# First-pass statistics reworked: GpSimd folds half of each chunk for the mean and a quarter for the squared maximum, with a new engine split, PSUM layout and Vector order

A Trainium2 kernel in raw Bass, reviewed for correctness before it was run.

## The reference

~~~python
import numpy as np
import jax
import jax.numpy as jnp
def _softmax(x, axis=-1):
    return jax.nn.softmax(x, axis=axis)
def _gelu(x):
    return jax.nn.gelu(x, approximate=True)
def _silu(x):
    return jax.nn.silu(x)
def _sigmoid(x):
    return jax.nn.sigmoid(x)
def _layernorm(x, axis=-1, eps=1e-5):
    m = jnp.mean(x, axis=axis, keepdims=True)
    v = jnp.var(x, axis=axis, keepdims=True)
    return (x - m) / jnp.sqrt(v + eps)
def _scatter_add(tgt, idx, src, axis=0):
    return tgt.at[idx].add(src)
def _segment_sum(src, seg, n):
    return jax.ops.segment_sum(src, seg, n)
kernel_name = 'mk_conv_preact_d1_conv_nchw64_bc1bca'
def setup_inputs(seed: int = 0):
    np.random.seed(seed)
    _w = jnp.asarray
    def _rec_inputs():
        import jax
        import jax.numpy as jnp
        _gk = jax.random.key(seed)
        x = -7.109e-05 + 0.9999 * jax.random.normal(jax.random.fold_in(_gk, 1), (16, 64, 256, 256), jnp.float32)
        return x
    x = _rec_inputs()
    def _L0_conv_setup():
        import jax, jax.numpy as jnp
        import numpy as np
        EPS = 1e-08
        QMAX = 127.0
        def _act_quant(x):
            xc = jnp.clip(x, -8.0, 8.0)
            s = jnp.maximum(jnp.max(jnp.abs(jax.lax.stop_gradient(xc))), EPS) / QMAX
            x_int = jnp.clip(jnp.round(xc / s), -QMAX, QMAX)
            return xc + jax.lax.stop_gradient(x_int * s - xc)
        def _weight_quant(w):
            s = jnp.maximum(jnp.mean(jnp.abs(w), axis=(1, 2, 3), keepdims=True), EPS)
            w_q = jnp.clip(jnp.round(w / s), -1.0, 1.0)
            return w + jax.lax.stop_gradient(w_q * s - w)
        key = jax.random.key(seed)
        k1, k2 = jax.random.split(key)
        x = jax.random.normal(k1, (16, 64, 256, 256), dtype=jnp.float32)
        w = jax.random.normal(k2, (64, 64, 1, 1), dtype=jnp.float32) * np.sqrt(2.0 / 64.0)
        return {'x': x, 'weight': w}
    _L0_conv_all = _L0_conv_setup()
    _L0_conv_in = {k: v for k, v in _L0_conv_all.items() if k in ('weight', )}
    del _L0_conv_all
    return {
        "x": x,
        "L0_conv_weight": _L0_conv_in["weight"],
    }
def reference(x, L0_conv_weight):
    import jax
    import jax.numpy as jnp
    def _L0_conv_ref(x, weight):
        import jax, jax.numpy as jnp
        import numpy as np
        EPS = 1e-08
        QMAX = 127.0
        def _act_quant(x):
            xc = jnp.clip(x, -8.0, 8.0)
            s = jnp.maximum(jnp.max(jnp.abs(jax.lax.stop_gradient(xc))), EPS) / QMAX
            x_int = jnp.clip(jnp.round(xc / s), -QMAX, QMAX)
            return xc + jax.lax.stop_gradient(x_int * s - xc)
        def _weight_quant(w):
            s = jnp.maximum(jnp.mean(jnp.abs(w), axis=(1, 2, 3), keepdims=True), EPS)
            w_q = jnp.clip(jnp.round(w / s), -1.0, 1.0)
            return w + jax.lax.stop_gradient(w_q * s - w)
        xq = _act_quant(x)
        wq = _weight_quant(weight)
        return jax.lax.conv_general_dilated(xq, wq, window_strides=(1, 1), padding=((0, 0), (0, 0)), lhs_dilation=(1, 1), rhs_dilation=(1, 1), dimension_numbers=('NCHW', 'OIHW', 'NCHW'), feature_group_count=1)
    def _gn(v, G=32, eps=1e-5):
        B_, C_, H_, W_ = v.shape
        g = v.reshape(B_, G, C_ // G, H_, W_)
        m = jnp.mean(g, axis=(2, 3, 4), keepdims=True)
        s = jnp.var(g, axis=(2, 3, 4), keepdims=True)
        return ((g - m) / jnp.sqrt(s + eps)).reshape(v.shape)
    def _ln_c(v, eps=1e-6):
        m = jnp.mean(v, axis=1, keepdims=True)
        s = jnp.var(v, axis=1, keepdims=True)
        return (v - m) / jnp.sqrt(s + eps)
    def _ln_t(v, eps=1e-5):
        m = jnp.mean(v, axis=-1, keepdims=True)
        s = jnp.var(v, axis=-1, keepdims=True)
        return (v - m) / jnp.sqrt(s + eps)
    def _to_tokens(v):
        B_, C_, H_, W_ = v.shape
        return v.reshape(B_, C_, H_ * W_).transpose(0, 2, 1)
    def _from_tokens(t, like):
        B_, C_, H_, W_ = like.shape
        return t.transpose(0, 2, 1).reshape(B_, C_, H_, W_)
    x = x + _L0_conv_ref(_gn(x), L0_conv_weight)
    return x
_drawn_inputs = setup_inputs
def setup_inputs(seed=0):
    import zlib
    import numpy as np
    out = dict(_drawn_inputs(seed))
    spreads = {}
    factors = {}
    for name, (base, spread) in spreads.items():
        noise = np.random.default_rng([zlib.crc32(name.encode()), seed]).standard_normal(out[name].shape)
        drawn = base * np.exp(spread * noise) if base else spread * noise
        out[name] = jnp.asarray(drawn.astype(out[name].dtype))
    for name, factor in factors.items():
        out[name] = (out[name] * factor).astype(out[name].dtype)
    return out
~~~

## The kernel before

This version passed the check below.

~~~python
from contextlib import ExitStack
import concourse.bass as bass
from concourse import mybir
ALU = mybir.AluOpType
ACT = mybir.ActivationFunctionType
AX_X = mybir.AxisListType.X
F32 = mybir.dt.float32
BF16 = mybir.dt.bfloat16
P = 128
COLS = 4096
HALF = COLS // 2
KEPT = 4
RING1 = 7
RING2 = 8
SLOTS = RING1 + KEPT
TURN = 2 * RING1
PRE = 8
BANK = 512
GROUPS_NORM = 32
GN_EPS = 1e-5
QUANT_EPS = 1e-8
QMAX = 127.0
CLIP = 8.0
ROUND = 1.5 * 2**23
SUM_PE = 5 * BANK
SUM_DVE = BANK
SUM_ACT = COLS - SUM_PE - SUM_DVE
def preact_quant_conv_kernel(nc: bass.Bass, x: bass.AP, weight: bass.AP, out: bass.AP):
    B, C, H, W = x.shape
    PIX = H * W
    CO = weight.shape[0]
    assert CO == C and 2 * C == P
    group_size = C // GROUPS_NORM * PIX
    TILES = B
    TC = C * PIX // (P * COLS)
    CHUNKS = TILES * TC
    N1 = CHUNKS - TC
    REST = TC - KEPT
    USES = REST + N1
    TURNS = (N1 - PRE) // TURN
    SHIFT = (-(USES - RING1)) % RING1
    EARLY = SLOTS + KEPT
    GC = P // (group_size // COLS)
    BLOCK1 = P // GC
    BLOCK2 = BLOCK1 // TC
    OWN = P // TC
    assert GC == 4 and BLOCK1 == 32 and BLOCK2 == 4 and OWN == GC * BLOCK2
    assert PRE + TURNS * TURN == N1 and TURNS * HALF == KEPT * COLS
    assert TC < EARLY <= 2 * TC and TC == RING2 and REST <= RING1
    flat = x.rearrange("b c h w -> (b c h w)")
    x_chunks = flat.rearrange("(k p f) -> k p f", p=P, f=COLS)
    x_rows = flat.rearrange("(t p c f) -> t c p f", p=P, c=TC, f=COLS)
    out_rows = out.rearrange("b c h w -> (b c h w)").rearrange("(t p c f) -> t c p f", p=P, c=TC, f=COLS)
    w_rows = weight.rearrange("o i a b -> o (i a b)")
    with ExitStack() as ctx:
        def sb(name, shape, dt=F32):
            return ctx.enter_context(nc.sbuf_tensor(name, shape, dt))
        def sem(name):
            return ctx.enter_context(nc.semaphore(name))
        ring = sb("ring", [P, SLOTS, COLS])
        halves = ring[:, :, :].rearrange("p s (h f) -> p (s h) f", h=2)
        levels = sb("levels", [P, 2, HALF])
        ints = sb("ints", [P, 2, HALF], BF16)
        kept_squares = levels[:, 0, :]
        act_junk = [ints[:, 0, b * 1024:(b + 1) * 1024] for b in range(2)]
        dve_junk = [ints[:, 1, b * SUM_DVE:(b + 1) * SUM_DVE] for b in range(2)]
        pair_junk = ints[:, 1, :]
        act_sums = sb("act_sums", [P, 2])
        dve_sums = sb("dve_sums", [P, 2])
        first_sums = sb("first_sums", [P, TC])
        first_sum = sb("first_sum", [P, 1])
        first_sq_sums = sb("first_sq_sums", [P, REST + TURNS])
        first_sq_maxs = sb("first_sq_maxs", [P, REST + TURNS])
        group_stats = sb("group_stats", [P, 2, N1 + 1])
        square_sums = sb("square_sums", [P, N1 + 1])
        square_maxs = sb("square_maxs", [P, N1 + 1])
        largest = sb("largest", [P, 1])
        peak = sb("peak", [1, 2])
        amax = sb("amax", [P, 8])
        row_stats = sb("row_stats", [P, 2, TILES])
        act_affine = sb("act_affine", [P, 2, TILES])
        tile_affine = sb("tile_affine", [P, 2, 2, 1])
        out_scale = sb("out_scale", [P, 1])
        w_small = sb("w_small", [P, 4])
        w_lhsT = sb("w_lhsT", [P, P], BF16)
        ident = sb("ident", [P, P])
        neg_mean1 = sb("neg_mean1", [P, P])
        neg_mean2 = sb("neg_mean2", [P, P])
        pick = sb("pick", [P, P])
        ones_row = sb("ones_row", [1, P])
        own_chunk = sb("own_chunk", [P, TC])
        bench, taken = levels[:, 1, :], [0]
        def small(cols):
            taken[0] += cols
            assert taken[0] <= HALF
            return bench[:, taken[0] - cols:taken[0]]
        w_dup = small(C)
        w_below = small(C)
        w_half = small(C // 2).bitcast(BF16)
        w_tern = small(P // 2).bitcast(BF16)
        ident_bf = small(P // 2).bitcast(BF16)
        in_block1 = small(P // BLOCK1)
        in_block2 = small(P // BLOCK2)
        heads1 = small(P // BLOCK1)
        parity = small(2)
        var_eps = small(N1 + 1)
        std = small(N1 + 1)
        work = small(2 * (N1 + 1)).rearrange("p (s n) -> p s n", s=2)
        by_row = small(2 * N1).rearrange("p (s t k) -> p s t k", s=2, k=TC)
        product = ctx.enter_context(nc.psum_tensor("product", [P, 2, HALF], F32))
        banks = product[:, :, :].rearrange("p h (b n) -> p (h b) n", n=BANK)
        parts_ps = [banks[:, b, 0:SUM_DVE] for b in range(2)]
        means_ps = [banks[:, 2 + b, 0:1] for b in range(2)]
        w_ps = banks[:, 4, 0:P]
        picked_ps = banks[:, 4, 0:2 * (N1 + 1)]
        first_mean_ps = banks[:, 5, 0:1]
        var_ps = banks[:, 5, 0:N1 + 1]
        row_ps = banks[0:1, 6, 0:P]
        peak_ps = banks[:, 7, 0:1]
        w_loaded = sem("w_loaded")
        filled = sem("filled")
        masked = sem("masked")
        masks_ready = sem("masks_ready")
        ident_ready = sem("ident_ready")
        matrices_ready = sem("matrices_ready")
        w_tern_ready = sem("w_tern_ready")
        w_transposed = sem("w_transposed")
        w_lhsT_ready = sem("w_lhsT_ready")
        kept_loaded = [sem(f"kept_loaded{c}") for c in range(KEPT)]
        first_summed = sem("first_summed")
        first_mean_made = sem("first_mean_made")
        first_mean_kept = sem("first_mean_kept")
        kept_squared = sem("kept_squared")
        first_merged = sem("first_merged")
        grouped = [sem(f"grouped{s}") for s in range(RING1)]
        act_summed = sem("act_summed")
        dve_summed = sem("dve_summed")
        part_made = sem("part_made")
        mean_made = sem("mean_made")
        mean_kept = sem("mean_kept")
        squared = sem("squared")
        maxed = sem("maxed")
        var_made = sem("var_made")
        var_kept = sem("var_kept")
        std_guess = sem("std_guess")
        rows_maxed = sem("rows_maxed")
        row_turned = sem("row_turned")
        picked = sem("picked")
        peak_kept = sem("peak_kept")
        peak_spread = sem("peak_spread")
        amax_guess = sem("amax_guess")
        quant_ready = sem("quant_ready")
        vec_step = sem("vec_step")
        loaded = [sem(f"loaded{s}") for s in range(SLOTS)]
        tile_affine_set = sem("tile_affine_set")
        scaled = sem("scaled")
        round_done = sem("round_done")
        clip_done = sem("clip_done")
        multiplied = sem("multiplied")
        combined = sem("combined")
        kept_stored = [sem(f"kept_stored{c}") for c in range(KEPT)]
        stored = [sem(f"stored{s}") for s in range(SLOTS)]
        def slot1(i):
            return (i + SHIFT) % RING1
        def loads1(i, t):
            first = [k for k in range(RING1) if slot1(k) == slot1(i)][0]
            return t * (16 * TURN // RING1) + 16 * ((i - first) // RING1 + 1)
        def slot2(t, c):
            if isinstance(t, int) and t * TC + c < EARLY:
                m = t * TC + c
                return RING1 + m if m < KEPT else m - KEPT
            return (c - EARLY + 2 * TC) % RING2
        def uses2(t, c):
            if isinstance(t, int) and t * TC + c < EARLY:
                return 1
            return t + ((c - EARLY) // RING2 + 2)
        block = ctx.enter_context(nc.Block())
        @block.sync
        def _(sp):
            for c in range(KEPT):
                sp.dma_start(ring[:, RING1 + c, :], x_rows[0, c]).then_inc(kept_loaded[c], 16)
            for i in range(REST):
                sp.dma_start(ring[:, slot1(i), :], x_rows[0, KEPT + i]).then_inc(grouped[slot1(i)], 16)
            def load1(g, t):
                i = REST + g
                if i >= RING1:
                    sp.wait_ge(maxed, t * TURN + (i - RING1 + 1))
                sp.dma_start(ring[:, slot1(i), :], x_chunks[t * TURN + (TC + g)]).then_inc(grouped[slot1(i)], 16)
            for g in range(PRE):
                load1(g, 0)
            with sp.Fori(0, TURNS) as t:
                for g in range(PRE, PRE + TURN):
                    load1(g, t)
            def load2(t, c):
                s = slot2(t, c)
                m = t * TC + c
                if isinstance(t, int) and m < SLOTS:
                    sp.wait_ge(maxed, USES - SLOTS + m + 1)
                elif isinstance(t, int) and m < EARLY:
                    sp.wait_ge(kept_stored[m - SLOTS], 16)
                else:
                    sp.wait_ge(stored[s], 16 * (uses2(t, c) - 1))
                sp.dma_start(ring[:, s, :], x_rows[t, c]).then_inc(loaded[s], 16)
            for c in range(KEPT, TC):
                load2(0, c)
            for c in range(TC):
                load2(1, c)
            with sp.Fori(2, TILES) as t:
                for c in range(TC):
                    load2(t, c)
            for c in range(KEPT):
                sp.wait_ge(kept_stored[c], 16)
            for s in range(SLOTS):
                last = max(m for m in range(KEPT, CHUNKS) if slot2(m // TC, m % TC) == s)
                sp.wait_ge(stored[s], 16 * uses2(last // TC, last % TC))
        @block.gpsimd
        def _(pool):
            pool.memset(own_chunk[:, :], 1.0).then_inc(filled, 1)
            pool.memset(in_block1, 1.0).then_inc(filled, 1)
            pool.memset(in_block2, 1.0).then_inc(filled, 1)
            pool.memset(heads1, 0.0).then_inc(filled, 1)
            pool.memset(ident[:, :], 0.0).then_inc(filled, 1)
            pool.memset(ident_bf, 0.0).then_inc(filled, 1)
            pool.wait_ge(filled, 6)
            for m, width, n in ((ident[:, :], 1, P), (ident_bf, 1, P), (heads1, BLOCK1, P // BLOCK1)):
                pool.affine_select(out=m, in_=m, compare_op=ALU.not_equal, fill=1.0, base=0,
                                   pattern=[[-width, n]], channel_multiplier=1).then_inc(ident_ready, 1)
            tables = [(own_chunk[:, :], OWN), (in_block1, BLOCK1), (in_block2, BLOCK2)]
            for table, width in tables:
                pool.affine_select(out=table, in_=table, compare_op=ALU.is_ge, fill=0.0, base=0,
                                   pattern=[[-width, P // width]], channel_multiplier=1).then_inc(masked, 1)
            pool.wait_ge(masked, 3)
            for table, width in tables:
                pool.affine_select(out=table, in_=table, compare_op=ALU.is_ge, fill=0.0, base=width - 1,
                                   pattern=[[width, P // width]], channel_multiplier=-1).then_inc(masks_ready, 1)
        @block.scalar
        def _(act):
            for h in range(2):
                act.dma_start(w_dup[h:P:2, :], w_rows).then_inc(w_loaded, 16)
            def sums(g, t):
                i = REST + g
                act.wait_ge(grouped[slot1(i)], loads1(i, t))
                nc.scalar.activation(act_junk[g % 2][:, 0:SUM_ACT], ring[:, slot1(i), COLS - SUM_ACT:COLS], ACT.Copy,
                                     accum_out=act_sums[:, g % 2:g % 2 + 1]).then_inc(act_summed, 1)
            def squares(g, t):
                k = t * TURN + g
                chunk = ring[:, slot1(REST + g), :]
                act.wait_ge(mean_kept, k + 1)
                nc.scalar.activation(chunk, chunk, ACT.Square, bias=group_stats[:, 0, bass.ds(k, 1)],
                                     accum_out=square_sums[:, bass.ds(k, 1)]).then_inc(squared, 1)
            def squares_of_rest(i):
                chunk = ring[:, slot1(i), :]
                act.wait_ge(first_mean_kept, 1)
                nc.scalar.activation(chunk, chunk, ACT.Square, bias=group_stats[:, 0, N1:N1 + 1],
                                     accum_out=first_sq_sums[:, i:i + 1]).then_inc(squared, 1)
            def squares_of_kept(t):
                nc.scalar.activation(kept_squares, halves[:, bass.ds(t + 2 * RING1, 1), :], ACT.Square,
                                     bias=group_stats[:, 0, N1:N1 + 1],
                                     accum_out=first_sq_sums[:, bass.ds(t + REST, 1)]).then_inc(kept_squared, 1)
            def turn(t, last=False):
                for g in range(PRE, PRE + TURN):
                    if not (last and g + 1 == PRE + TURN):
                        sums(g + 1, t)
                    squares(g, t)
                    if g == PRE + 1:
                        squares_of_kept(t)
            for i in range(REST):
                squares_of_rest(i)
                if i == 1:
                    sums(0, 0)
            for g in range(PRE):
                sums(g + 1, 0)
                squares(g, 0)
            with act.Fori(0, TURNS - 1) as t:
                turn(t)
            turn(TURNS - 1, last=True)
            act.wait_ge(var_kept, 1)
            nc.scalar.activation(std, var_eps, ACT.Sqrt).then_inc(std_guess, 1)
            act.wait_ge(peak_spread, 1)
            nc.scalar.activation(amax[:, 0:1], peak_ps, ACT.Sqrt).then_inc(amax_guess, 1)
            act.wait_ge(quant_ready, 1)
            def store(t, c):
                s = slot2(t, c)
                done = kept_stored[c] if isinstance(t, int) and t == 0 and c < KEPT else stored[s]
                act.wait_ge(combined, t * (2 * TC) + 2 * (c + 1))
                act.dma_start(out_rows[t, c], ring[:, s, :]).then_inc(done, 16)
            def row_tile(t):
                for c in range(TC):
                    a = c // (TC // 2)
                    if c % (TC // 2) == 0:
                        nc.scalar.activation(tile_affine[:, a, :, :], act_affine[:, :, bass.ds(t, 1)],
                                             ACT.Copy).then_inc(tile_affine_set, 1)
                        act.wait_ge(tile_affine_set, t * 2 + (a + 1))
                    s = slot2(t, c)
                    if isinstance(t, int) and t == 0 and c < KEPT:
                        act.wait_ge(kept_loaded[c], 16)
                    else:
                        act.wait_ge(loaded[s], 16 * uses2(t, c))
                    for h in range(2):
                        if not (isinstance(t, int) and t == 0 and c == 0):
                            act.wait_ge(round_done, t * (2 * TC) + (2 * c + h - 1))
                        nc.scalar.activation(levels[:, h, :], halves[:, 2 * s + h, :], ACT.Identity,
                                             bias=tile_affine[:, a, 1, :],
                                             scale=tile_affine[:, a, 0, :]).then_inc(scaled, 1)
                    if c > 0:
                        store(t, c - 1)
                    elif not (isinstance(t, int) and t == 0):
                        store(t - 1, TC - 1)
            row_tile(0)
            row_tile(1)
            with act.Fori(2, TILES) as t:
                row_tile(t)
            store(TILES - 1, TC - 1)
        @block.vector
        def _(dve):
            steps = [0]
            def then(instruction):
                steps[0] += 1
                instruction.then_inc(vec_step, 1)
                dve.wait_ge(vec_step, steps[0])
            nc.vector.memset(ones_row[:, :], 1.0).then_inc(matrices_ready, 1)
            dve.wait_ge(ident_ready, 3)
            nc.vector.tensor_scalar(pick[:, :].rearrange("p (k j e) -> p k j e", k=TC, j=GC),
                                    heads1.rearrange("p (k j e) -> p k j e", k=1, e=1)
                                    .broadcast_to([P, TC, GC, BLOCK2]),
                                    1.0, None, ALU.mult).then_inc(matrices_ready, 1)
            then(nc.vector.tensor_reduce(parity, ident[:, :].rearrange("p (i h) -> p h i", h=2), AX_X, ALU.add))
            dve.wait_ge(masks_ready, 3)
            for m, table, width in ((neg_mean1, in_block1, BLOCK1), (neg_mean2, in_block2, BLOCK2)):
                nc.vector.tensor_scalar(m[:, :].rearrange("p (q e) -> p q e", e=width),
                                        table.rearrange("p (q e) -> p q e", e=1).broadcast_to([P, P // width, width]),
                                        -1.0 / group_size, None, ALU.mult).then_inc(matrices_ready, 1)
            dve.wait_ge(w_loaded, 32)
            then(nc.vector.tensor_reduce(w_small[:, 0:1], w_dup, AX_X, ALU.add, apply_absolute_value=True))
            then(nc.vector.tensor_scalar(w_small[:, 1:2], w_small[:, 0:1], 1.0 / C, QUANT_EPS, ALU.mult, ALU.max))
            then(nc.vector.tensor_scalar(w_small[:, 2:3], w_small[:, 1:2], 0.5, None, ALU.mult))
            then(nc.vector.tensor_scalar(w_small[:, 3:4], w_small[:, 1:2], -0.5, None, ALU.mult))
            then(nc.vector.tensor_scalar(w_below, w_dup, w_small[:, 3:4], None, ALU.is_lt))
            then(nc.vector.scalar_tensor_tensor(w_half, w_dup, w_small[:, 2:3], w_below, ALU.is_gt, ALU.subtract))
            nc.vector.tensor_tensor(w_tern.rearrange("p (i h) -> p i h", h=2),
                                    w_half.rearrange("p (i h) -> p i h", h=1).broadcast_to([P, C, 2]),
                                    parity.rearrange("p (i h) -> p i h", i=1).broadcast_to([P, C, 2]),
                                    ALU.mult).then_inc(w_tern_ready, 1)
            dve.wait_ge(w_transposed, 1)
            nc.vector.tensor_copy(w_lhsT[:, :], w_ps).then_inc(w_lhsT_ready, 1)
            for c in range(TC):
                if c < KEPT:
                    s = RING1 + c
                    dve.wait_ge(kept_loaded[c], 16)
                else:
                    s = slot1(c - KEPT)
                    dve.wait_ge(grouped[s], loads1(c - KEPT, 0))
                then(nc.vector.scalar_tensor_tensor(pair_junk, halves[:, 2 * s, :], 0.0, halves[:, 2 * s + 1, :],
                                                    ALU.add, ALU.add, accum_out=first_sums[:, c:c + 1]))
            nc.vector.tensor_reduce(first_sum[:, :], first_sums[:, :], AX_X, ALU.add).then_inc(first_summed, 1)
            dve.wait_ge(first_mean_made, 1)
            nc.vector.tensor_copy(group_stats[:, 0, N1:N1 + 1], first_mean_ps).then_inc(first_mean_kept, 1)
            def sums(g, t):
                dve.wait_ge(part_made, t * TURN + (g + 1))
                nc.vector.scalar_tensor_tensor(dve_junk[g % 2], parts_ps[g % 2], -float(group_size // BLOCK1),
                                               ring[:, slot1(REST + g), SUM_PE:SUM_PE + SUM_DVE], ALU.mult, ALU.add,
                                               accum_out=dve_sums[:, g % 2:g % 2 + 1]).then_inc(dve_summed, 1)
            def keep_mean(g, t):
                k = t * TURN + g
                dve.wait_ge(mean_made, k + 1)
                nc.vector.tensor_copy(group_stats[:, 0, bass.ds(k, 1)], means_ps[g % 2]).then_inc(mean_kept, 1)
            def maxima(g, t):
                k = t * TURN + g
                dve.wait_ge(squared, k + (REST + 1))
                nc.vector.tensor_reduce(square_maxs[:, bass.ds(k, 1)], ring[:, slot1(REST + g), :], AX_X,
                                        ALU.max).then_inc(maxed, 1)
            def maxima_of_rest(i):
                dve.wait_ge(squared, i + 1)
                nc.vector.tensor_reduce(first_sq_maxs[:, i:i + 1], ring[:, slot1(i), :], AX_X,
                                        ALU.max).then_inc(maxed, 1)
            def maxima_of_kept(t):
                dve.wait_ge(kept_squared, t + 1)
                return nc.vector.tensor_reduce(first_sq_maxs[:, bass.ds(t + REST, 1)], kept_squares, AX_X, ALU.max)
            def merge_first():
                nc.vector.tensor_reduce(square_sums[:, N1:N1 + 1], first_sq_sums[:, :], AX_X,
                                        ALU.add).then_inc(first_merged, 1)
                then(nc.vector.tensor_reduce(square_maxs[:, N1:N1 + 1], first_sq_maxs[:, :], AX_X, ALU.max))
            def turn(t, last=False):
                for g in range(PRE, PRE + TURN):
                    if not (last and g + 2 >= PRE + TURN):
                        sums(g + 2, t)
                    if not (last and g + 1 >= PRE + TURN):
                        keep_mean(g + 1, t)
                    else:
                        dve.wait_ge(var_made, 1)
                        nc.vector.tensor_scalar(var_eps, var_ps, -1.0, GN_EPS,
                                                ALU.mult, ALU.add).then_inc(var_kept, 1)
                    maxima(g, t)
                    if g == PRE + 1:
                        if last:
                            then(maxima_of_kept(t))
                            merge_first()
                        else:
                            maxima_of_kept(t)
            maxima_of_rest(0)
            sums(0, 0)
            maxima_of_rest(1)
            sums(1, 0)
            maxima_of_rest(2)
            keep_mean(0, 0)
            maxima_of_rest(3)
            for g in range(PRE):
                sums(g + 2, 0)
                keep_mean(g + 1, 0)
                maxima(g, 0)
            with dve.Fori(0, TURNS - 1) as t:
                turn(t)
            turn(TURNS - 1, last=True)
            half_rstd = group_stats[:, 1, :]
            dve.wait_ge(std_guess, 1)
            then(nc.vector.reciprocal(work[:, 0, :], std))
            then(nc.vector.tensor_tensor(work[:, 1, :], work[:, 0, :], var_eps, ALU.mult))
            then(nc.vector.tensor_tensor(work[:, 0, :], work[:, 1, :], std, ALU.add))
            then(nc.vector.reciprocal(half_rstd, work[:, 0, :]))
            dve.wait_ge(maxed, USES)
            then(nc.vector.tensor_tensor(work[:, 0, :], square_maxs[:, :], half_rstd, ALU.mult))
            then(nc.vector.tensor_tensor(work[:, 1, :], work[:, 0, :], half_rstd, ALU.mult))
            nc.vector.tensor_reduce(largest[:, :], work[:, 1, :], AX_X, ALU.max).then_inc(rows_maxed, 1)
            dve.wait_ge(row_turned, 1)
            then(nc.vector.tensor_reduce(peak[:, 0:1], row_ps, AX_X, ALU.max))
            then(nc.vector.tensor_scalar(peak[:, 0:1], peak[:, 0:1], 4.0, CLIP * CLIP, ALU.mult, ALU.min))
            nc.vector.tensor_scalar(peak[:, 1:2], peak[:, 0:1], QUANT_EPS * QUANT_EPS, None,
                                    ALU.max).then_inc(peak_kept, 1)
            own = own_chunk[:, :].rearrange("p (t k) -> p t k", t=1).broadcast_to([P, TILES - 1, TC])
            dve.wait_ge(picked, 1)
            for i in range(2):
                at = picked_ps[:, i * (N1 + 1):i * (N1 + 1) + N1].rearrange("p (t k) -> p t k", k=TC)
                then(nc.vector.tensor_tensor(by_row[:, i, :, :], at, own, ALU.mult))
            then(nc.vector.tensor_reduce(row_stats[:, :, 1:TILES], by_row, AX_X, ALU.add))
            then(nc.vector.tensor_copy(row_stats[:, :, 0:1], group_stats[:, :, N1:N1 + 1]))
            dve.wait_ge(amax_guess, 1)
            then(nc.vector.reciprocal(amax[:, 1:2], amax[:, 0:1]))
            then(nc.vector.tensor_tensor(amax[:, 2:3], amax[:, 1:2], peak_ps, ALU.mult))
            then(nc.vector.tensor_tensor(amax[:, 3:4], amax[:, 2:3], amax[:, 0:1], ALU.add))
            then(nc.vector.reciprocal(amax[:, 4:5], amax[:, 3:4]))
            then(nc.vector.tensor_scalar(amax[:, 5:6], amax[:, 4:5], 4.0 * QMAX, None, ALU.mult))
            then(nc.vector.tensor_scalar(act_affine[:, 0, :], row_stats[:, 1, :], amax[:, 5:6], None, ALU.mult))
            then(nc.vector.tensor_tensor(act_affine[:, 1, :], act_affine[:, 0, :], row_stats[:, 0, :], ALU.mult))
            nc.vector.tensor_scalar(out_scale[:, :], amax[:, 3:4], 0.5 / QMAX, w_small[:, 1:2],
                                    ALU.mult, ALU.mult).then_inc(quant_ready, 1)
            dve.wait_ge(quant_ready, 1)
            def quantise(h, u):
                dve.wait_ge(scaled, u + 1)
                nc.vector.tensor_scalar(ints[:, h, :], levels[:, h, :], ROUND, -ROUND,
                                        ALU.add, ALU.add).then_inc(round_done, 1)
                dve.wait_ge(round_done, u + 1)
                nc.vector.tensor_scalar(ints[:, h, :], ints[:, h, :], QMAX, -QMAX,
                                        ALU.min, ALU.max).then_inc(clip_done, 1)
            def combine(s, h, u):
                dve.wait_ge(multiplied, u + 1)
                part = halves[:, 2 * s + h, :]
                nc.vector.scalar_tensor_tensor(part, product[:, h, :], out_scale[:, :], part,
                                               ALU.mult, ALU.add).then_inc(combined, 1)
            quantise(0, 0)
            def row_tile(t, last=False):
                for c in range(TC):
                    for h in range(2):
                        u = t * (2 * TC) + (2 * c + h)
                        if not (last and c + 1 == TC and h == 1):
                            quantise(1 - h, u + 1)
                        combine(slot2(t, c), h, u)
            row_tile(0)
            row_tile(1)
            with dve.Fori(2, TILES - 1) as t:
                row_tile(t)
            row_tile(TILES - 1, last=True)
        @block.tensor
        def _(pe):
            pe.wait_ge(matrices_ready, 4)
            pe.wait_ge(w_tern_ready, 1)
            pe.matmul(w_ps, w_tern, ident_bf, start=True, stop=True).then_inc(w_transposed, 1)
            def part(g, t):
                i = REST + g
                pe.wait_ge(grouped[slot1(i)], loads1(i, t))
                for n in range(SUM_PE // BANK):
                    mm = pe.matmul(parts_ps[g % 2], neg_mean1[:, :], ring[:, slot1(i), n * BANK:(n + 1) * BANK],
                                   start=(n == 0), stop=(n + 1 == SUM_PE // BANK))
                mm.then_inc(part_made, 1)
            def mean(g, t):
                pe.wait_ge(dve_summed, t * TURN + (g + 1))
                pe.matmul(means_ps[g % 2], neg_mean1[:, :], dve_sums[:, g % 2:g % 2 + 1], start=True, stop=False)
                pe.wait_ge(act_summed, t * TURN + (g + 1))
                pe.matmul(means_ps[g % 2], neg_mean1[:, :], act_sums[:, g % 2:g % 2 + 1],
                          start=False, stop=True).then_inc(mean_made, 1)
            def turn(t, last=False):
                for g in range(PRE, PRE + TURN):
                    mean(g, t)
                    if not (last and g + 2 >= PRE + TURN):
                        part(g + 2, t)
            pe.wait_ge(first_summed, 1)
            pe.matmul(first_mean_ps, neg_mean2[:, :], first_sum[:, :], start=True, stop=True).then_inc(first_mean_made, 1)
            part(0, 0)
            part(1, 0)
            for g in range(PRE):
                mean(g, 0)
                part(g + 2, 0)
            with pe.Fori(0, TURNS - 1) as t:
                turn(t)
            turn(TURNS - 1, last=True)
            pe.wait_ge(first_merged, 1)
            pe.matmul(var_ps[:, N1:N1 + 1], neg_mean2[:, :], square_sums[:, N1:N1 + 1], start=True, stop=True)
            pe.wait_ge(squared, USES)
            pe.matmul(var_ps[:, 0:N1], neg_mean1[:, :], square_sums[:, 0:N1], start=True, stop=True).then_inc(var_made, 1)
            pe.wait_ge(rows_maxed, 1)
            pe.matmul(row_ps, largest[:, :], ident[:, :], start=True, stop=True).then_inc(row_turned, 1)
            pe.matmul(picked_ps, pick[:, :], group_stats[:, :, :].rearrange("p s n -> p (s n)"),
                      start=True, stop=True).then_inc(picked, 1)
            pe.wait_ge(peak_kept, 1)
            pe.matmul(peak_ps, ones_row[:, :], peak[:, 1:2], start=True, stop=True).then_inc(peak_spread, 1)
            pe.wait_ge(w_lhsT_ready, 1)
            pe.wait_ge(quant_ready, 1)
            def row_tile(t):
                for c in range(TC):
                    for h in range(2):
                        u = t * (2 * TC) + (2 * c + h)
                        pe.wait_ge(clip_done, u + 1)
                        if not (isinstance(t, int) and t == 0 and c == 0):
                            pe.wait_ge(combined, u - 1)
                        for n in range(HALF // BANK):
                            mm = pe.matmul(product[:, h, n * BANK:(n + 1) * BANK], w_lhsT[:, :],
                                           ints[:, h, n * BANK:(n + 1) * BANK], start=True, stop=True)
                        mm.then_inc(multiplied, 1)
            row_tile(0)
            with pe.Fori(1, TILES) as t:
                row_tile(t)
_INS = ['x', 'L0_conv_weight']
_OUTS = [((16, 64, 256, 256), 'float32')]
def kernel(**inputs):
    import numpy as _np
    import concourse.bacc as _bacc
    from concourse import mybir as _mybir
    from concourse.bass_utils import run_bass_kernel_spmd as _run
    nc = _bacc.Bacc("TRN2", target_bir_lowering=False, num_devices=1)
    arrays, args = {}, []
    for name in _INS:
        a = _np.ascontiguousarray(inputs[name])
        arrays[f"in_{name}_dram"] = a
        args.append(nc.dram_tensor(f"in_{name}_dram", a.shape, _mybir.dt.from_np(a.dtype), kind="ExternalInput").ap())
    for i, (shape, dtype) in enumerate(_OUTS):
        dt = _mybir.dt.from_np(_np.dtype(dtype))
        args.append(nc.dram_tensor(f"out_{i}_dram", shape, dt, kind="ExternalOutput").ap())
    preact_quant_conv_kernel(nc, *args)
    r = _run(nc, [arrays], core_ids=[0])
    return r.results[0]["out_0_dram"]
~~~

## The change

The first pass needs each chunk's group mean, centred sum of squares and squared maximum. The change takes the partial sum off ScalarE. TensorE now reduces the first 2048 columns into a 1024-wide PSUM pair of banks, GpSimd adds the other two quarters into a 1024-wide fp32 buffer, and one VectorE instruction combines and accumulates both. GpSimd also folds the last quarter of the squares into the third by maximum, so VectorE reduces 3072 columns instead of 4096, and VectorE's maxima run one chunk later to hide the extra hop.

~~~diff
--- before.py
+++ after.py
@@ -21,11 +21,10 @@
 QUANT_EPS = 1e-8
 QMAX = 127.0
 CLIP = 8.0
 ROUND = 1.5 * 2**23
-SUM_PE = 5 * BANK
-SUM_DVE = BANK
-SUM_ACT = COLS - SUM_PE - SUM_DVE
+SUM_PE = COLS // 2
+FOLD = COLS // 4
 def preact_quant_conv_kernel(nc: bass.Bass, x: bass.AP, weight: bass.AP, out: bass.AP):
     B, C, H, W = x.shape
     PIX = H * W
     CO = weight.shape[0]
@@ -61,12 +60,10 @@
         halves = ring[:, :, :].rearrange("p s (h f) -> p (s h) f", h=2)
         levels = sb("levels", [P, 2, HALF])
         ints = sb("ints", [P, 2, HALF], BF16)
         kept_squares = levels[:, 0, :]
-        act_junk = [ints[:, 0, b * 1024:(b + 1) * 1024] for b in range(2)]
-        dve_junk = [ints[:, 1, b * SUM_DVE:(b + 1) * SUM_DVE] for b in range(2)]
+        folded_x = [ints[:, b, :].bitcast(F32) for b in range(2)]
         pair_junk = ints[:, 1, :]
-        act_sums = sb("act_sums", [P, 2])
         dve_sums = sb("dve_sums", [P, 2])
         first_sums = sb("first_sums", [P, TC])
         first_sum = sb("first_sum", [P, 1])
         first_sq_sums = sb("first_sq_sums", [P, REST + TURNS])
@@ -108,16 +105,16 @@
         work = small(2 * (N1 + 1)).rearrange("p (s n) -> p s n", s=2)
         by_row = small(2 * N1).rearrange("p (s t k) -> p s t k", s=2, k=TC)
         product = ctx.enter_context(nc.psum_tensor("product", [P, 2, HALF], F32))
         banks = product[:, :, :].rearrange("p h (b n) -> p (h b) n", n=BANK)
-        parts_ps = [banks[:, b, 0:SUM_DVE] for b in range(2)]
-        means_ps = [banks[:, 2 + b, 0:1] for b in range(2)]
-        w_ps = banks[:, 4, 0:P]
-        picked_ps = banks[:, 4, 0:2 * (N1 + 1)]
-        first_mean_ps = banks[:, 5, 0:1]
-        var_ps = banks[:, 5, 0:N1 + 1]
-        row_ps = banks[0:1, 6, 0:P]
-        peak_ps = banks[:, 7, 0:1]
+        parts_ps = [product[:, 0, b * FOLD:(b + 1) * FOLD] for b in range(2)]
+        means_ps = [banks[:, 4 + b, 0:1] for b in range(2)]
+        first_mean_ps = banks[:, 6, 0:1]
+        w_ps = banks[:, 7, 0:P]
+        var_ps = banks[:, 6, 0:N1 + 1]
+        picked_ps = banks[:, 7, 0:2 * (N1 + 1)]
+        row_ps = banks[0:1, 4, 0:P]
+        peak_ps = banks[:, 5, 0:1]
         w_loaded = sem("w_loaded")
         filled = sem("filled")
         masked = sem("masked")
         masks_ready = sem("masks_ready")
@@ -132,9 +129,10 @@
         first_mean_kept = sem("first_mean_kept")
         kept_squared = sem("kept_squared")
         first_merged = sem("first_merged")
         grouped = [sem(f"grouped{s}") for s in range(RING1)]
-        act_summed = sem("act_summed")
+        x_folded = sem("x_folded")
+        squares_folded = sem("squares_folded")
         dve_summed = sem("dve_summed")
         part_made = sem("part_made")
         mean_made = sem("mean_made")
         mean_kept = sem("mean_kept")
@@ -232,17 +230,40 @@
             pool.wait_ge(masked, 3)
             for table, width in tables:
                 pool.affine_select(out=table, in_=table, compare_op=ALU.is_ge, fill=0.0, base=width - 1,
                                    pattern=[[width, P // width]], channel_multiplier=-1).then_inc(masks_ready, 1)
+            def fold_x(g, t):
+                i = REST + g
+                chunk = ring[:, slot1(i), :]
+                if isinstance(t, int) and t == 0 and g < 2:
+                    pool.wait_ge(first_summed, 1)
+                else:
+                    pool.wait_ge(dve_summed, t * TURN + (g - 1))
+                pool.wait_ge(grouped[slot1(i)], loads1(i, t))
+                pool.tensor_tensor(folded_x[g % 2], chunk[:, SUM_PE:SUM_PE + FOLD], chunk[:, SUM_PE + FOLD:COLS],
+                                   ALU.add).then_inc(x_folded, 1)
+            def fold_squares(g, t):
+                chunk = ring[:, slot1(REST + g), :]
+                pool.wait_ge(squared, t * TURN + (REST + g + 1))
+                pool.tensor_tensor(chunk[:, COLS - 2 * FOLD:COLS - FOLD], chunk[:, COLS - 2 * FOLD:COLS - FOLD],
+                                   chunk[:, COLS - FOLD:COLS], ALU.max).then_inc(squares_folded, 1)
+            def turn(t, last=False):
+                for g in range(PRE, PRE + TURN):
+                    if not (last and g + 2 >= PRE + TURN):
+                        fold_x(g + 2, t)
+                    fold_squares(g, t)
+            fold_x(0, 0)
+            fold_x(1, 0)
+            for g in range(PRE):
+                fold_x(g + 2, 0)
+                fold_squares(g, 0)
+            with pool.Fori(0, TURNS - 1) as t:
+                turn(t)
+            turn(TURNS - 1, last=True)
         @block.scalar
         def _(act):
             for h in range(2):
                 act.dma_start(w_dup[h:P:2, :], w_rows).then_inc(w_loaded, 16)
-            def sums(g, t):
-                i = REST + g
-                act.wait_ge(grouped[slot1(i)], loads1(i, t))
-                nc.scalar.activation(act_junk[g % 2][:, 0:SUM_ACT], ring[:, slot1(i), COLS - SUM_ACT:COLS], ACT.Copy,
-                                     accum_out=act_sums[:, g % 2:g % 2 + 1]).then_inc(act_summed, 1)
             def squares(g, t):
                 k = t * TURN + g
                 chunk = ring[:, slot1(REST + g), :]
                 act.wait_ge(mean_kept, k + 1)
@@ -256,25 +277,19 @@
             def squares_of_kept(t):
                 nc.scalar.activation(kept_squares, halves[:, bass.ds(t + 2 * RING1, 1), :], ACT.Square,
                                      bias=group_stats[:, 0, N1:N1 + 1],
                                      accum_out=first_sq_sums[:, bass.ds(t + REST, 1)]).then_inc(kept_squared, 1)
-            def turn(t, last=False):
+            def turn(t):
                 for g in range(PRE, PRE + TURN):
-                    if not (last and g + 1 == PRE + TURN):
-                        sums(g + 1, t)
                     squares(g, t)
                     if g == PRE + 1:
                         squares_of_kept(t)
             for i in range(REST):
                 squares_of_rest(i)
-                if i == 1:
-                    sums(0, 0)
             for g in range(PRE):
-                sums(g + 1, 0)
                 squares(g, 0)
-            with act.Fori(0, TURNS - 1) as t:
+            with act.Fori(0, TURNS) as t:
                 turn(t)
-            turn(TURNS - 1, last=True)
             act.wait_ge(var_kept, 1)
             nc.scalar.activation(std, var_eps, ACT.Sqrt).then_inc(std_guess, 1)
             act.wait_ge(peak_spread, 1)
             nc.scalar.activation(amax[:, 0:1], peak_ps, ACT.Sqrt).then_inc(amax_guess, 1)
@@ -356,19 +371,20 @@
             dve.wait_ge(first_mean_made, 1)
             nc.vector.tensor_copy(group_stats[:, 0, N1:N1 + 1], first_mean_ps).then_inc(first_mean_kept, 1)
             def sums(g, t):
                 dve.wait_ge(part_made, t * TURN + (g + 1))
-                nc.vector.scalar_tensor_tensor(dve_junk[g % 2], parts_ps[g % 2], -float(group_size // BLOCK1),
-                                               ring[:, slot1(REST + g), SUM_PE:SUM_PE + SUM_DVE], ALU.mult, ALU.add,
+                dve.wait_ge(x_folded, t * TURN + (g + 1))
+                nc.vector.scalar_tensor_tensor(folded_x[g % 2], parts_ps[g % 2], -float(group_size // BLOCK1),
+                                               folded_x[g % 2], ALU.mult, ALU.add,
                                                accum_out=dve_sums[:, g % 2:g % 2 + 1]).then_inc(dve_summed, 1)
             def keep_mean(g, t):
                 k = t * TURN + g
                 dve.wait_ge(mean_made, k + 1)
                 nc.vector.tensor_copy(group_stats[:, 0, bass.ds(k, 1)], means_ps[g % 2]).then_inc(mean_kept, 1)
             def maxima(g, t):
                 k = t * TURN + g
-                dve.wait_ge(squared, k + (REST + 1))
-                nc.vector.tensor_reduce(square_maxs[:, bass.ds(k, 1)], ring[:, slot1(REST + g), :], AX_X,
+                dve.wait_ge(squares_folded, k + 1)
+                nc.vector.tensor_reduce(square_maxs[:, bass.ds(k, 1)], ring[:, slot1(REST + g), 0:COLS - FOLD], AX_X,
                                         ALU.max).then_inc(maxed, 1)
             def maxima_of_rest(i):
                 dve.wait_ge(squared, i + 1)
                 nc.vector.tensor_reduce(first_sq_maxs[:, i:i + 1], ring[:, slot1(i), :], AX_X,
@@ -381,17 +397,13 @@
                                         ALU.add).then_inc(first_merged, 1)
                 then(nc.vector.tensor_reduce(square_maxs[:, N1:N1 + 1], first_sq_maxs[:, :], AX_X, ALU.max))
             def turn(t, last=False):
                 for g in range(PRE, PRE + TURN):
+                    if not (last and g + 1 >= PRE + TURN):
+                        keep_mean(g + 1, t)
                     if not (last and g + 2 >= PRE + TURN):
                         sums(g + 2, t)
-                    if not (last and g + 1 >= PRE + TURN):
-                        keep_mean(g + 1, t)
-                    else:
-                        dve.wait_ge(var_made, 1)
-                        nc.vector.tensor_scalar(var_eps, var_ps, -1.0, GN_EPS,
-                                                ALU.mult, ALU.add).then_inc(var_kept, 1)
-                    maxima(g, t)
+                    maxima(g - 1, t)
                     if g == PRE + 1:
                         if last:
                             then(maxima_of_kept(t))
                             merge_first()
@@ -400,18 +412,23 @@
             maxima_of_rest(0)
             sums(0, 0)
             maxima_of_rest(1)
             sums(1, 0)
+            keep_mean(0, 0)
             maxima_of_rest(2)
-            keep_mean(0, 0)
-            maxima_of_rest(3)
             for g in range(PRE):
+                keep_mean(g + 1, 0)
                 sums(g + 2, 0)
-                keep_mean(g + 1, 0)
-                maxima(g, 0)
+                if g == 0:
+                    maxima_of_rest(3)
+                else:
+                    maxima(g - 1, 0)
             with dve.Fori(0, TURNS - 1) as t:
                 turn(t)
             turn(TURNS - 1, last=True)
+            dve.wait_ge(var_made, 1)
+            nc.vector.tensor_scalar(var_eps, var_ps, -1.0, GN_EPS, ALU.mult, ALU.add).then_inc(var_kept, 1)
+            maxima(PRE + TURN - 1, TURNS - 1)
             half_rstd = group_stats[:, 1, :]
             dve.wait_ge(std_guess, 1)
             then(nc.vector.reciprocal(work[:, 0, :], std))
             then(nc.vector.tensor_tensor(work[:, 1, :], work[:, 0, :], var_eps, ALU.mult))
@@ -476,18 +493,19 @@
             pe.matmul(w_ps, w_tern, ident_bf, start=True, stop=True).then_inc(w_transposed, 1)
             def part(g, t):
                 i = REST + g
                 pe.wait_ge(grouped[slot1(i)], loads1(i, t))
-                for n in range(SUM_PE // BANK):
-                    mm = pe.matmul(parts_ps[g % 2], neg_mean1[:, :], ring[:, slot1(i), n * BANK:(n + 1) * BANK],
-                                   start=(n == 0), stop=(n + 1 == SUM_PE // BANK))
+                for b in range(FOLD // BANK):
+                    for n in range(SUM_PE // FOLD):
+                        at = (b * (SUM_PE // FOLD) + n) * BANK
+                        mm = pe.matmul(parts_ps[g % 2][:, b * BANK:(b + 1) * BANK], neg_mean1[:, :],
+                                       ring[:, slot1(i), at:at + BANK],
+                                       start=(n == 0), stop=(n + 1 == SUM_PE // FOLD))
                 mm.then_inc(part_made, 1)
             def mean(g, t):
                 pe.wait_ge(dve_summed, t * TURN + (g + 1))
-                pe.matmul(means_ps[g % 2], neg_mean1[:, :], dve_sums[:, g % 2:g % 2 + 1], start=True, stop=False)
-                pe.wait_ge(act_summed, t * TURN + (g + 1))
-                pe.matmul(means_ps[g % 2], neg_mean1[:, :], act_sums[:, g % 2:g % 2 + 1],
-                          start=False, stop=True).then_inc(mean_made, 1)
+                pe.matmul(means_ps[g % 2], neg_mean1[:, :], dve_sums[:, g % 2:g % 2 + 1],
+                          start=True, stop=True).then_inc(mean_made, 1)
             def turn(t, last=False):
                 for g in range(PRE, PRE + TURN):
                     mean(g, t)
                     if not (last and g + 2 >= PRE + TURN):
~~~

## The check

The check is the build for the chip, then a run in the instruction-level simulator with its race detector on. The run must end, and the outputs must be finite and agree with the reference within bounds. The ways it can end:

A. it passes
B. a data race: two accesses to the same memory (SBUF, PSUM or DRAM) that nothing orders, a PSUM bank conflict among them
C. a semaphore race: a wait that different increments can meet, or an increment or clear that is not ordered with a wait and can change what the wait sees
D. deadlock or hang: instructions wait on each other for ever, whether the build finds the cycle, the simulator stops, or the run times out
E. NaN or inf turns up in an output or on the way
F. wrong values: finite, but they differ from the reference by more than the check allows
G. a read of memory that was never written or still holds another tile's data, or an access out of bounds
H. the build refuses the kernel: no space, an operand or instruction that the hardware rules do not allow, or a check of the builder such as low-precision accumulation
I. the chip stops the program with an error

## The review, before the run

Constants: TC=8, N1=120, REST=4, USES=124, TURN=14, PRE=8, TURNS=8, FOLD=1024, SUM_PE=2048.

**folded_x (aliases `ints`).** `ints[:, b, :].bitcast(F32)` gives 1024 fp32 columns. GpSimd writes it, and VectorE reads and overwrites it in `sums`.
- RAW: `dve.wait_ge(x_folded, t * TURN + (g + 1))`.
- Reuse: `fold_x(g+2)` waits `dve_summed >= g+1`, so `sums(g)` is finished.
- The first two fills wait `first_summed`, which follows every `pair_junk` write to `ints[:, 1, :]`.
- `quantise` writes `ints` on VectorE after the last `sums`.

**Ring slots.** PE `part(g)` and `fold_x(g)` read x, and both wait `grouped`. ACT squares in place behind `mean_kept`. That follows `mean_made`, then `dve_summed`, then both `part_made` and `x_folded`, so dropping ACT's own `grouped` wait is covered transitively.
- `fold_squares` waits `squared >= REST+g+1`, and `maxima` waits `squares_folded >= k+1`.
- The reload waits `maxed`, so the GpSimd read of columns 3072:4096 is covered too.
- `maxed` still rises in chunk order: rest 0 to 3, then g = 0, 1, and so on. Rest 3 moves to trip g=0, and `maxima(0)` comes at g=1.

**PSUM.** `parts_ps` takes banks 0–1 and 2–3, and the means take banks 4 and 5.
- `part(g+2)` follows `mean(g)`, which waits for `sums(g)`; VectorE may read the other pair meanwhile.
- `mean(g+2)` needs `sums(g+2)`, which follows `keep_mean(g+1)` in VectorE order, so bank 4+g%2 has been read.
- Each 512-column bank has its own start/stop pair, at columns 0/512 and 1024/1536. All 1024 columns are written before the read.
- One VectorE read across two banks is legal; `combine` already spans four.
- The tail uses bank 6 for variance, 4 for the row, 7 for picked and 5 for the peak. VectorE reads bank 7 while ACT or PE use bank 5, so there is no overlap. `w_ps` and `first_mean_ps` are evacuated long before banks 7 and 6 are used again.

**dve_sums.** `sums(g+2)` waits `part_made >= g+3`, and that `part` follows `mean(g)` on PE. `keep_mean(g+1)` now comes first as well.

**kept_squares.** ACT rewrites it after `squares(9, t)`, which needs `keep_mean(9, t)` on VectorE. That follows `maxima_of_kept(t-1)`.

**Counts.**
- `x_folded`: 2+8+7·14+12 = 120.
- `squares_folded`: 8+8·14 = 120.
- `sums`: 2+8+98+12 = 120.
- `keep_mean`: 1+8+98+13 = 120.
- `maxima`: 7+112+1 = 120; `maxed` reaches 124 = USES.
- ACT now runs all eight turns in one loop, because `squares` never looks ahead.

**Deadlock.** VectorE trip g runs `keep_mean(g+1)`, `sums(g+2)`, `maxima(g-1)`.
- `mean(g+1)` needs `sums(g+1)`, from the previous trip.
- `fold_x(g+2)` sits behind `fold_squares(g-1)` on GpSimd. That needs `squares(g-1)` and so `keep_mean(g-1)`, two trips back.
- The load for chunk g+2 needs `maxed >= g`, and at trip g at least g+3 have been made.
- At the end `var_made` does not need the delayed `maxima(119)`, so moving that after `var_kept` closes no cycle.
- Across turns, 14 is even and a multiple of 7, so parity and slots repeat.

**Numerics.** A column of `parts` is −blocksum/131072. Times −4096 it gives blocksum/32, and summing over 32 partitions restores blocksum. Adding the folded half gives the negated group mean. ACT accumulates the square sums before the maximum fold, and columns 0:3072 then hold the full maximum.

**GpSimd rules.** Operands are SBUF only and each partition uses its own data. The Trainium skill page "GPSIMD Engine Reference" warns of stale reads only for partitions another core wrote, which does not occur here. Output identical to the first input is elementwise safe.

**Least trusted place:** the two-stage aliasing of `ints` (bf16 junk, fp32 fold, later bf16 levels) together with the bitcast. Extents, alignment and ordering all work out.

Chances: A 87%, B 4%, C 1%, D 2%, E 0.5%, F 2%, G 0.5%, H 2.5%, I 0.5%.

Forecast: A

## The result

The version was refused by the build.

~~~text
AssertionError: tensor_tensor on nc.gpsimd: max with in0 dt.float32, in1 dt.float32 and out dt.float32 has no Pool-engine datapath: with a floating-point out the Pool engine runs only pow, or add, subtract and mult on floating-point inputs (neuron-cc: NCC_IBIR766 "the Pool engine only supports pow/add/subtract/mult for float TensorTensor", or NCC_IXCG966 / NCC_IXCG083 when in0 is a 32- or 64-bit integer); use nc.vector.tensor_tensor
  line 565, in kernel: preact_quant_conv_kernel(nc, *args)
  line 214, in preact_quant_conv_kernel: @block.gpsimd
  line 258, in _: fold_squares(g, 0)
  line 247, in fold_squares: pool.tensor_tensor(chunk[:, COLS - 2 * FOLD:COLS - FOLD], chunk[:, COLS - 2 * FOLD:COLS - FOLD],
~~~

## Why

**The fault.** The new helper `fold_squares` issues a floating-point maximum on the Pool engine:

`pool.tensor_tensor(chunk[:, COLS - 2 * FOLD:COLS - FOLD], chunk[:, COLS - 2 * FOLD:COLS - FOLD],`
`chunk[:, COLS - FOLD:COLS], ALU.max).then_inc(squares_folded, 1)`

All three operands are slices of one ring slot. The ring is made by `ring = sb("ring", [P, SLOTS, COLS])`, and `sb` defaults to `dt=F32`. The operation is therefore a maximum of two fp32 inputs into an fp32 output.

The message states the rule. With a floating-point output, the Pool engine's `tensor_tensor` runs only `pow`, or add, subtract and mult on floating-point inputs. Max is not among them.

**How the build reaches it.** The Pool block emits its memsets and `affine_select` calls, then `fold_x(0, 0)` and `fold_x(1, 0)`. The loop `for g in range(PRE)` follows, with `fold_x(g + 2, 0)` and then `fold_squares(g, 0)`. The trace names the latter call.

The rule as printed depends only on the operation and the dtypes, not on `g`, so the first trip, g = 0, must already be refused. Three `fold_x` calls come before it in that block and drew no objection. They are fp32 adds into an fp32 buffer, a form the message lists as supported.

**What has nothing to do with it.** The refusal does not turn on the semaphore counts, the PSUM layout, the ring reuse or the in-place output. The sum half of the change, `fold_x` with `x_folded`, is not named by the message either.

**Repair.** None is shown. The smallest one the evidence supports, not run, drops the fold of the squares and keeps the fold of x:

- Delete `fold_squares` and its two calls in the Pool block.
- In `maxima`, restore `dve.wait_ge(squared, k + (REST + 1))` and reduce `ring[:, slot1(REST + g), :]` over all 4096 columns, as the earlier version did.
- `squares_folded` then has no user and can be removed.

This removes the unsupported instruction, so it cures the refusal rather than hiding it. The wait arithmetic holds: ScalarE raises `squared` four times for the rest chunks and once per later chunk, so REST + k + 1 means chunk k is squared. The slot reload still waits on `maxed`, which follows `squared`. `squared` follows `mean_kept`, `mean_made`, `dve_summed` and `x_folded`, so GpSimd has finished reading the slot by then.

The price is that VectorE scans the last 1024 columns again. The message's own suggestion, `nc.vector.tensor_tensor`, would be legal by its wording, but it puts the fold on the engine the change tried to relieve. It would also need a wait between the fold and the reduce.

**What is not settled.** The build stopped inside the Pool block. The scalar, vector and tensor blocks come later in the code, and neither they nor the simulator with its race detector were reached. Whether the rest of the change builds, runs without a race and gives the right values was not run.

## On a chip

No harm on a chip is shown, because the kernel is refused before a program exists, and the message cites the neuron-cc error NCC_IBIR766 for the same rule. The message says Pool has no datapath for this maximum, so the objection concerns the engine and not only a checker's taste. What silicon would do with the instruction if it were forced through is not shown.

## The review in hindsight

The review missed the fault and put H at 2.5%. The gap is in its "GpSimd rules" paragraph, whose statements the message does not contradict but which left out the operation: "Operands are SBUF only and each partition uses its own data", ending with "Output identical to the first input is elementwise safe." It checked which memory, which core and which overlap. It never asked whether Pool has the operation `ALU.max` for fp32, and assumed that an elementwise operation known from VectorE also exists on Pool.

The code gave a warning, though not a proof. In the version that passed, Pool ran, apart from waits, only `memset` and `affine_select`, and every fp32 maximum was issued through `nc.vector`. The change put two operations through `pool.tensor_tensor` for the first time, `ALU.add` and `ALU.max`, so neither had a precedent in the passing code. Each needed its own check against the engine's list of operations. The engine-selection table of the Trainium skill page "GPSIMD Engine Reference" does not settle it, since it names max only in advice to prefer VectorE for speed.

The place the review trusted least, the aliasing of `ints`, is not what the build objected to. Its counts and orderings are neither confirmed nor refuted by this result.

## What to carry to other kernels

When work moves to another engine, check every operation together with its input and output dtypes on that engine before tracing semaphores; one supported operation does not vouch for its neighbour. By the message above, a Pool `tensor_tensor` with a floating-point output takes only `pow`, or add, subtract and mult on floating-point inputs, so an fp32 maximum has to stay off it. Give extra weight to any engine and operation pair that the last passing version did not use.
